# Two causal attention layers, each with output projection, residual and layer normalization

A Trainium2 kernel in raw Bass for eight cores, and a series of changes to it. Each change is traced through the code, then its result is given.

The kernel runs sixteen heads of causal attention twice, first with one shared key and value and then with per-head ones, and closes each pass with an output projection, a residual and a layer norm. Each head takes twenty steps: TensorE forms scores in `s_ps`, ScalarE exponentiates them into four rotating `pt` tiles, GpSimd masks the diagonal blocks, VectorE sums them in `acc`, and TensorE accumulates values in `c_ps`. Projections for the next head are a generator that `feed` advances by cost units, using two PSUM banks `pj` in turn, with `stats` and `shift` inserted to set the exponential's bias. All SBUF addresses are fixed by hand, and rows are reused between phases. Order between engines comes from semaphore tokens: each emitted item waits on a list of (semaphore, count) pairs, and most raise their engine's or their transfer's own semaphore.

## The inputs

The reference program's inputs, by name, type and shape, before any split over the cores:

~~~text
L0_attn_x: float32 [8, 2048, 2048]
L0_attn_Wqkv_w: float32 [2304, 2048]
L0_attn_Wqkv_b: float32 [2304]
L0_attn_out_w: float32 [2048, 2048]
L0_attn_out_b: float32 [2048]
L0_ffn_Wa: float32 [2048, 6144]
L0_ffn_Wp: float32 [2048, 2048]
L0_ffn_w_std: float32 [16]
L0_ffn_w_rec: float32 [16]
~~~

## The kernel

This version passes the check below.

~~~python
import math
import contextlib
from collections import deque
import numpy as np
import concourse.bass as bass
import concourse.mybir as mybir
from concourse.bass_utils import run_bass_kernel_spmd
F32 = mybir.dt.float32
BF16 = mybir.dt.bfloat16
AF = mybir.ActivationFunctionType
ALU = mybir.AluOpType
AX = mybir.AxisListType
S = 2048
D = 2048
H = 16
NCH = D // 128
NJ = S // 128
NW = S // 512
ISQ = 1.0 / math.sqrt(128.0)
EPS = 1e-5
ENGINES = ("tensor", "vector", "scalar", "gpsimd", "sync")
CONST0 = 16928
A0 = 20288
B0 = A0 + 65536
WS0 = B0 + 65536
WV0 = WS0 + 3 * 4096
X0 = WV0 + 8192
class Prog:
    def __init__(self, nc):
        self.nc = nc
        self.items = {e: [] for e in ENGINES}
        self.counts = {}
    def tok(self, name):
        return (name, self.counts[name])
    def sem(self, name):
        self.counts.setdefault(name, 0)
        return name
    def do(self, eng, fn, waits=(), inc=None, inc_by=1):
        flat = []
        for t in waits:
            if t is None:
                continue
            if isinstance(t, list):
                flat.extend(x for x in t if x is not None)
            else:
                flat.append(t)
        tokv = None
        if inc is not None:
            self.sem(inc)
            self.counts[inc] += inc_by
            tokv = (inc, self.counts[inc])
        self.items[eng].append((fn, flat, inc, inc_by))
        return tokv
    def pe(self, fn, waits=(), inc=True):
        return self.do("tensor", fn, waits=waits, inc="mm" if inc else None)
    def ve(self, fn, waits=()):
        return self.do("vector", fn, waits=waits, inc="ve")
    def ac(self, fn, waits=()):
        return self.do("scalar", fn, waits=waits, inc="ac")
    def gp(self, fn, waits=()):
        return self.do("gpsimd", fn, waits=waits, inc="gp")
    def dma(self, eng, sem, out_ap, in_ap, waits=(), **kw):
        def fn(e, out_ap=out_ap, in_ap=in_ap, kw=kw):
            return e.dma_start(out_ap, in_ap, **kw)
        return self.do(eng, fn, waits=waits, inc=sem, inc_by=16)
    def emit(self):
        nc = self.nc
        with contextlib.ExitStack() as es:
            handles = {n: es.enter_context(nc.semaphore(n)) for n in self.counts}
            with nc.Block() as block:
                for eng_name in ENGINES:
                    items = self.items[eng_name]
                    if not items:
                        continue
                    def body(eng, items=items):
                        waited = {}
                        for fn, waits, inc, inc_by in items:
                            for (sname, val) in waits:
                                if waited.get(sname, 0) < val:
                                    eng.wait_ge(handles[sname], val)
                                    waited[sname] = val
                            ins = fn(eng)
                            if inc is not None:
                                ins.then_inc(handles[inc], inc_by)
                    getattr(block, eng_name)(body)
def head_steps():
    out = []
    for w in range(NW):
        for p in range(2 * w):
            out.append((w, "full", 2 * p))
        out.append((w, "a", 4 * w))
        out.append((w, "b", 4 * w + 2))
    return out
STEPS = head_steps()
NST = len(STEPS)
WIN_END = [max(i for i, s in enumerate(STEPS) if s[0] == w) for w in range(NW)]
WIN_BEG = [min(i for i, s in enumerate(STEPS) if s[0] == w) for w in range(NW)]
def pieces(w, kind, chunk):
    if kind == "full":
        return [(chunk, 0, 0, 512), (chunk + 1, 0, 512, 512)]
    if kind == "a":
        return [(chunk, 0, 0, 512), (chunk + 1, 128, 512, 384)]
    return [(chunk, 256, 0, 256), (chunk + 1, 384, 256, 128)]
def build_program():
    nc = bass.Bass("TRN2", target_bir_lowering=False)
    x_d = nc.dram_tensor("x", [S, D], F32, kind="ExternalInput")
    xT_d = nc.dram_tensor("xT", [NW, 128, NCH, 512], F32, kind="ExternalInput")
    wq_d = nc.dram_tensor("wq", [18, 128, NCH * 128], F32, kind="ExternalInput")
    bqk_d = nc.dram_tensor("bqk", [128, 18], F32, kind="ExternalInput")
    bv_d = nc.dram_tensor("bv", [128, 128], F32, kind="ExternalInput")
    wo_d = nc.dram_tensor("wo", [4, H, 128, 512], F32, kind="ExternalInput")
    bo_d = nc.dram_tensor("bo", [128, D], F32, kind="ExternalInput")
    wqk_d = nc.dram_tensor("wqk", [H, 2, 128, NCH * 128], F32, kind="ExternalInput")
    wv_d = nc.dram_tensor("wv", [H // 2, 128, NCH * 256], F32, kind="ExternalInput")
    wp_d = nc.dram_tensor("wp", [4, H, 128, 512], F32, kind="ExternalInput")
    csel_d = nc.dram_tensor("csel", [128, H], F32, kind="ExternalInput")
    wrec_d = nc.dram_tensor("wrecb", [128, H], F32, kind="ExternalInput")
    out_d = nc.dram_tensor("out", [S, D], F32, kind="ExternalOutput")
    x2_d = nc.dram_tensor("x2_res", [S, D], F32, kind="Internal")
    rr_d = nc.dram_tensor("rr_res", [2 * H, NW, 512], F32, kind="Internal")
    P = Prog(nc)
    def at(name, shape, dt, off):
        return nc.alloc_sbuf_tensor_at(name, shape, dt, offset=off)
    cpos = [CONST0]
    def const(name, shape, dt):
        size = 4 if dt == F32 else 2
        for n in shape[1:]:
            size *= n
        off = cpos[0]
        cpos[0] += (size + 31) // 32 * 32
        assert cpos[0] <= A0
        return at(name, shape, dt, off)
    bqk = const("bqk_sb", [128, 18], F32)
    bqs = const("bqs", [128, H], F32)
    bv = const("bv_sb", [128, 128], F32)
    strip = const("strip", [128, 224], BF16)
    csel = const("csel_sb", [128, H], F32)
    wrecb = const("wrec_sb", [128, H], F32)
    colk = const("colk", [128, H], F32)
    colq = const("colq", [128, H], F32)
    m01 = const("m01", [128, H], F32)
    ltmp = const("ltmp", [128, NCH * 8], F32)
    mhat = [const(f"mhat{i}", [128, 1], F32) for i in range(2)]
    identf = const("identf", [128, 128], F32)
    mbias = [const(f"mbias{i}", [128, 1], F32) for i in range(2)]
    lsum = [const(f"lsum{i}", [128, 1], F32) for i in range(2)]
    lsq = [const(f"lsq{i}", [128, 1], F32) for i in range(2)]
    lnm = [const(f"lnm{i}", [128, 1], F32) for i in range(2)]
    lms = [const(f"lms{i}", [128, 1], F32) for i in range(2)]
    lvar = [const(f"lvar{i}", [128, 1], F32) for i in range(2)]
    lrec = [const(f"lrec{i}", [128, 1], F32) for i in range(2)]
    linv = [const(f"linv{i}", [128, 1], F32) for i in range(2)]
    bufA = at("bufA", [128, H * S], BF16, A0)
    bufB = at("bufB", [128, H * S], BF16, B0)
    ws = [at(f"ws{i}", [128, NCH * 128], BF16, WS0 + 4096 * i) for i in range(3)]
    wk1 = at("wk1", [128, NCH * 128], BF16, WV0)
    wv1 = at("wv1", [128, NCH * 128], BF16, WV0 + 4096)
    wv2 = at("wv2", [128, NCH * 256], BF16, WV0)
    def row(name, off, cols, dt):
        return at(name, [128, cols], dt, X0 + off)
    kT = row("kT", 0, S, BF16)
    v1 = row("v1", 4096, S, BF16)
    q1 = [row(f"q1_{i}", 8192 + 4096 * i, S, BF16) for i in range(2)]
    pt1 = [row(f"pt1_{i}", 16384 + 2048 * i, 1024, BF16) for i in range(4)]
    acc1 = row("acc1", 32768, 1024, F32)
    hi1 = row("hi1", 36864, 512, BF16)
    lo1 = row("lo1", 37888, 512, BF16)
    cf1 = [row(f"cf1_{i}", 38912 + 2048 * i, 512, F32) for i in range(5)]
    cf1.append(row("cf1_5", 55296, 512, F32))
    rb1 = [row(f"rb1_{i}", 49152 + 2048 * i, 512, F32) for i in range(2)]
    r41 = row("r41", 53248, 512, F32)
    zs = [row(f"z{i}", 8192 * i, D, F32) for i in range(4)]
    x2bf = [row(f"x2bf{i}", 32768 + 4096 * i, D, BF16) for i in range(2)]
    sqs = row("sqs", 40960, 512, F32)
    bo = at("bo_sb", [128, D], F32, WV0)
    k2 = [row("k2_0", 0, S, BF16), row("k2_1", 20480, S, BF16)]
    q2 = [row("q2_0", 4096, S, BF16), row("q2_1", 24576, S, BF16)]
    v2 = [row(f"v2_{i}", 8192 + 4096 * i, S, BF16) for i in range(3)]
    pt2 = [row(f"pt2_{i}", 28672 + 2048 * i, 1024, BF16) for i in range(4)]
    acc2 = row("acc2", 36864, 1024, F32)
    hi2 = row("hi2", 40960, 512, BF16)
    lo2 = row("lo2", 41984, 512, BF16)
    cf2 = [row(f"cf2_{i}", 43008 + 2048 * i, 512, F32) for i in range(5)]
    rb2 = [row("rb2", 53248, 512, F32)]
    r42 = row("r42", 55296, 512, F32)
    root = contextlib.ExitStack()
    def ps(name, cols):
        return root.enter_context(nc.psum_tensor(name, [128, cols], F32))
    s_ps = [ps("s_ps0", 1024), ps("s_ps1", 1024)]
    pj = [ps("pj0", 512), ps("pj1", 512)]
    c_ps = ps("c_ps", 512)
    l_ps = ps("l_ps", 512)
    banks = [pj[0][:, :], pj[1][:, :], s_ps[0][:, 0:512], s_ps[0][:, 512:1024],
             s_ps[1][:, 0:512], s_ps[1][:, 512:1024], c_ps[:, :], l_ps[:, :]]
    bank_free = [None] * 8
    pj_free = [None, None]
    pj_turn = [0]
    def next_pj():
        b = pj_turn[0] % 2
        pj_turn[0] += 1
        return b
    tok_small = [P.dma("sync", "ini0", bqk[:, :], bqk_d[:, :]),
                 P.dma("sync", "ini1", bv[:, :], bv_d[:, :])]
    tok_cs = P.dma("sync", "ini2", csel[:, :], csel_d[:, :])
    tok_wr = P.dma("sync", "ini3", wrecb[:, :], wrec_d[:, :])
    xT3 = bufB[:, :].rearrange("p (c s) -> p c s", c=NCH)
    tok_x = {}
    def load_x(w, parts):
        n = NCH // parts
        for i in range(parts):
            t = P.dma("gpsimd", f"xt{w}_{i}", xT3[:, i * n:(i + 1) * n, w * 512:(w + 1) * 512],
                      xT_d[w, :, i * n:(i + 1) * n, :])
            for c in range(i * n, (i + 1) * n):
                tok_x[(w, c)] = t
    tok_wk = P.dma("gpsimd", "lwk", wk1[:, :], wq_d[16, :, :])
    load_x(0, 4)
    tok_wv = P.dma("gpsimd", "lwv", wv1[:, :], wq_d[17, :, :])
    ws_tok = [None] * 3
    ws_tok[0] = P.dma("gpsimd", "ws0", ws[0][:, :], wq_d[0, :, :])
    load_x(1, 2)
    load_x(2, 2)
    load_x(3, 2)
    for i in (1, 2):
        ws_tok[i] = P.dma("gpsimd", f"ws{i}", ws[i][:, :], wq_d[i, :, :])
    t0 = P.gp(lambda g: g.memset(identf[:, :], 0.0))
    tok_ident = P.gp(lambda g: g.affine_select(
        out=identf[:, :], in_=identf[:, :], pattern=[[-1, 128]], compare_op=ALU.not_equal,
        fill=1.0, base=0, channel_multiplier=1), waits=[t0])
    t0 = P.ve(lambda v: v.memset(strip[:, :], 0.0))
    tok_strip = P.ve(lambda v: v.memset(strip[:, 96:128], 1.0), waits=[t0])
    tok_bqs = P.ve(lambda v: v.tensor_scalar_mul(bqs[:, :], bqk[:, 0:H], ISQ), waits=tok_small)
    t0 = P.ve(lambda v: v.tensor_scalar_max(csel[:, :], csel[:, :], 1e-8), waits=[tok_cs])
    tok_m01 = P.ve(lambda v: v.tensor_single_scalar(m01[:, :], wrecb[:, :], 0.1, ALU.is_gt),
                   waits=[tok_wr])
    tok_ck = P.ac(lambda s: s.activation(colk[:, :], csel[:, :], AF.Sqrt), waits=[t0])
    tok_cq = P.ac(lambda s: s.mul(colq[:, :], colk[:, :], ISQ), waits=[tok_ck])
    def gen_proj(lhs, rhs, waits_of, evac, free_after=None):
        b = next_pj()
        tok = None
        for c in range(NCH):
            wt = waits_of(c)
            if c == 0:
                wt = wt + [pj_free[b]]
            tok = P.pe(lambda t, c=c, b=b: t.matmul(pj[b][:, :], lhs(c), rhs(c),
                                                    start=(c == 0), stop=(c == NCH - 1)),
                       waits=wt, inc=(c == NCH - 1))
            if c == NCH - 1:
                pj_free[b] = evac(pj[b], tok)
                if free_after is not None:
                    free_after(tok)
            yield 1.0
    def run(gen):
        for _ in gen:
            pass
    class Att:
        def __init__(self, tag, row0, kbuf, qbuf, vbuf, ctx, pt, acc, hi, lo, cf, rb, r4,
                     bc_at, norm_at, bc_at_last, norm_at_last, rb_last,
                     cf_last):
            self.tag, self.row0 = tag, row0
            self.bc_at, self.norm_at, self.norm_at_last = bc_at, norm_at, norm_at_last
            self.bc_at_last = bc_at_last
            self.rb_last, self.cf_last = rb_last + [r4], cf_last
            self.rb_last_free, self.cf_last_free = [], []
            self.kbuf, self.qbuf, self.vbuf, self.ctx = kbuf, qbuf, vbuf, ctx
            self.pt, self.acc, self.hi, self.lo = pt, acc, hi, lo
            self.cf, self.rb, self.r4 = cf, rb, r4
            self.k_ok, self.q_ok, self.v_ok = {}, {}, {}
            self.s_done = {}
            self.pv_done = {}
            self.mb_ok, self.mh_ok = {}, {}
            self.s_tok = {}
            self.exp_tok = {}
            self.p_ok = {}
            self.pt_pe = [None] * 4
            self.pt_ve = [None] * 4
            self.c_free = None
            self.cf_ok = {}
            self.cf_free = [None] * len(cf)
            self.hl_src_read = None
            self.hl_free = None
            self.hi_ok = None
            self.lo_ok = None
            self.fold_ok = None
            self.l_tok = {}
            self.r_tok, self.ro_tok = {}, {}
            self.rb_ok = {}
            self.rb_free = [None] * len(rb)
            self.norm_tok = {}
            self.stream = None
            self.used = 0.0
            self.inserts = deque()
            self.guard = []
            self.ctx_guard = []
            self.first_pt = []
        def feed(self, target):
            while self.used < target:
                cost = next(self.stream, None) if self.stream is not None else None
                if cost is None:
                    self.stream = None
                    cost = target - self.used
                self.used += cost
                while self.inserts and self.inserts[0][0] <= self.used:
                    self.inserts.popleft()[1]()
        def insert(self, after, fn):
            self.inserts.append((self.used + after, fn))
            self.inserts = deque(sorted(self.inserts, key=lambda e: e[0]))
        def stats(self, h):
            b = pj_turn[0] % 2
            q, k = self.qbuf(h), self.kbuf(h)
            e = h % 2
            tm = P.pe(lambda t: t.matmul(pj[b][:, 0:S // 8], q[:, 0:S:16], k[:, 0:S:8],
                                         start=True, stop=True),
                      waits=[self.q_ok[(h, w)] for w in range(NW)] +
                            [self.k_ok[(h, w)] for w in range(NW)] + [pj_free[b]])
            self.mh_ok[h] = P.ve(lambda v: v.reduce_max(mhat[e][:, :], pj[b][:, 0:S // 8],
                                                        axis=AX.X), waits=[tm])
            pj_free[b] = self.mh_ok[h]
        def shift(self, h):
            if h in self.mb_ok:
                return
            b = pj_turn[0] % 2
            e = h % 2
            tm = P.pe(lambda t: t.matmul(pj[b][:, 0:128], mhat[e][:, :].broadcast_to([128, 128]),
                                         identf[:, :], start=True, stop=True),
                      waits=[self.mh_ok[h], tok_ident, pj_free[b]])
            self.mb_ok[h] = P.ve(lambda v: v.reduce_max(mbias[e][:, :], pj[b][:, 0:128],
                                                        axis=AX.X, negate=True),
                                 waits=[tm, self.exp_tok.get((h - 1) * NST - 1)])
            pj_free[b] = self.mb_ok[h]
        def scores(self, g):
            h, i = g // NST, g % NST
            w, kind, chunk = STEPS[i]
            if i == 0:
                self.shift(h)
            sp = s_ps[g % 2]
            q, k = self.qbuf(h), self.kbuf(h)
            pcs = pieces(w, kind, chunk)
            def mm(t):
                last = None
                for (c, q0, o, n) in pcs:
                    last = t.matmul(sp[:, o:o + n], k[:, c * 128:(c + 1) * 128],
                                    q[:, w * 512 + q0:w * 512 + q0 + n], start=True, stop=True)
                return last
            self.s_tok[g] = P.pe(mm, waits=[self.q_ok[(h, w)], self.k_ok[(h, chunk // 4)],
                                            self.exp_tok.get(g - 2)] +
                                 ([bank_free[2 + 2 * (g % 2)], bank_free[3 + 2 * (g % 2)]]
                                  if g < 2 else []))
            if i in WIN_END:
                self.s_done[(h, w)] = self.s_tok[g]
            n = pcs[-1][2] + pcs[-1][3]
            b = g % 4
            pt = self.pt[b]
            self.exp_tok[g] = P.ac(lambda s: s.activation(pt[:, 0:n], sp[:, 0:n], AF.Exp,
                                                          bias=mbias[h % 2][:, :]),
                                   waits=[self.s_tok[g], self.mb_ok[h], self.pt_pe[b],
                                          self.pt_ve[b]] + (self.first_pt if g < 4 else []))
            ok = self.exp_tok[g]
            if kind != "full":
                step = pcs[1][2]
                blk = pt[:, 0:2 * step].rearrange("p (b n) -> p b n", b=2)[:, :, 0:128]
                ok = P.gp(lambda g_: g_.affine_select(
                    out=blk, in_=blk, pattern=[[0, 2], [1, 128]], compare_op=ALU.is_ge,
                    fill=0.0, base=0, channel_multiplier=-1), waits=[ok])
            self.p_ok[g] = ok
            self.sums(g)
        def sums(self, g):
            h, i = g // NST, g % NST
            w, kind, chunk = STEPS[i]
            acc = self.acc
            pt = self.pt[g % 4]
            ok = self.p_ok[g]
            first = WIN_BEG[w]
            if w == 0:
                if kind == "a":
                    t1 = P.ve(lambda v: v.tensor_copy(acc[:, 512:1024], pt[:, 0:512]),
                              waits=[ok, self.hl_src_read, self.fold_ok])
                    t = P.ve(lambda v: v.tensor_add(acc[:, 640:1024], acc[:, 640:1024],
                                                    pt[:, 512:896]), waits=[t1])
                else:
                    t1 = P.ve(lambda v: v.tensor_add(acc[:, 768:1024], acc[:, 768:1024],
                                                     pt[:, 0:256]), waits=[ok, self.acc_ok])
                    t = P.ve(lambda v: v.tensor_add(acc[:, 896:1024], acc[:, 896:1024],
                                                    pt[:, 256:384]), waits=[t1])
            elif i == first:
                self.first_tile = (pt, g % 4)
                return
            elif i == first + 1:
                p0, b0 = self.first_tile
                if kind == "full":
                    t = P.ve(lambda v: v.tensor_add(acc[:, :], p0[:, :], pt[:, :]),
                             waits=[ok, self.p_ok[g - 1], self.hl_src_read])
                else:
                    raise AssertionError
                self.pt_ve[b0] = t
            elif kind == "full":
                t = P.ve(lambda v: v.tensor_add(acc[:, :], acc[:, :], pt[:, :]),
                         waits=[ok, self.acc_ok])
            elif kind == "a":
                P.ve(lambda v: v.tensor_add(acc[:, 0:512], acc[:, 0:512], pt[:, 0:512]),
                     waits=[ok, self.acc_ok])
                t = P.ve(lambda v: v.tensor_add(acc[:, 640:1024], acc[:, 640:1024],
                                                pt[:, 512:896]))
            else:
                P.ve(lambda v: v.tensor_add(acc[:, 256:512], acc[:, 256:512], pt[:, 0:256]),
                     waits=[ok, self.acc_ok])
                t = P.ve(lambda v: v.tensor_add(acc[:, 896:1024], acc[:, 896:1024],
                                                pt[:, 256:384]))
            self.acc_ok = t
            self.pt_ve[g % 4] = t
            if i == WIN_END[w]:
                if w > 0:
                    t = P.ve(lambda v: v.tensor_add(acc[:, 0:512], acc[:, 0:512],
                                                    acc[:, 512:1024]), waits=[t])
                self.fold_ok = t
        def split_hi(self, w):
            src = self.acc[:, 512:1024] if w == 0 else self.acc[:, 0:512]
            self.hi_ok = P.ac(lambda s: s.copy(self.hi[:, :], src),
                              waits=[self.fold_ok, self.hl_free])
        def split_lo(self, w):
            src = self.acc[:, 512:1024] if w == 0 else self.acc[:, 0:512]
            self.lo_ok = P.ve(lambda v: v.tensor_sub(self.lo[:, :], src, self.hi[:, :]),
                              waits=[self.hi_ok, self.fold_ok, self.hl_free])
            self.hl_src_read = self.lo_ok
        def lsum(self, h, w):
            band = strip[:, 96 - 32 * w:224 - 32 * w]
            end = NW - 1 if h < H - 1 else NW - 2
            def mm(t):
                t.matmul(l_ps[:, :], band, self.hi[:, :], start=(w == 0), stop=False)
                return t.matmul(l_ps[:, :], band, self.lo[:, :], start=False, stop=(w == end))
            self.l_tok[h] = P.pe(mm, waits=[self.hi_ok, self.lo_ok, tok_strip] +
                                 ([self.r_tok.get(h - 1), bank_free[7]] if w == 0 else []))
            self.hl_free = self.l_tok[h]
        def recip(self, h):
            n = 128 if h < H - 1 else 96
            self.r_tok[h] = P.ve(lambda v: v.reciprocal(self.r4[0:n, :], l_ps[0:n, :]),
                                 waits=[self.l_tok[h], self.ro_tok.get(h - 1)])
            self.ro_tok[h] = P.dma("sync", f"{self.tag}ro", rr_d[self.row0 + h, 0:n // 32, :],
                                   self.r4[0:n:32, :], waits=[self.r_tok[h]])
        def rbuf(self, h, w):
            if h == H - 1:
                return self.rb_last[w], None
            n = (h * NW + w) % len(self.rb)
            return self.rb[n], n
        def cbuf(self, h, w):
            if h == H - 1 and self.cf_last[w] is not None:
                return self.cf_last[w], None
            n = (h * NW + w) % len(self.cf)
            return self.cf[n], n
        def bcast(self, h, w):
            rb, n = self.rbuf(h, w)
            free = self.rb_free[n] if n is not None else self.rb_last_free
            self.rb_ok[(h, w)] = P.dma("sync", f"{self.tag}bc{w}", rb[:, :],
                                       rr_d[self.row0 + h, w:w + 1, :].broadcast_to([128, 512]),
                                       waits=[self.ro_tok[h], free])
        def norm(self, h, w):
            rb, n = self.rbuf(h, w)
            cf, m = self.cbuf(h, w)
            t = P.ve(lambda v: v.tensor_mul(self.ctx[:, h * S + w * 512:h * S + (w + 1) * 512],
                                            cf[:, :], rb[:, :]),
                     waits=[self.rb_ok[(h, w)], self.cf_ok[(h, w)]] + self.ctx_guard)
            if n is not None:
                self.rb_free[n] = t
            if m is not None:
                self.cf_free[m] = t
            self.norm_tok[(h, w)] = t
        def tail(self):
            h, w = H - 1, NW - 1
            ones = strip[:, 96:97].broadcast_to([128, 128])
            def mm(t):
                t.matmul(l_ps[:, :], ones, self.hi[:, :], start=True, stop=False)
                return t.matmul(l_ps[:, :], ones, self.lo[:, :], start=False, stop=True)
            t = P.pe(mm, waits=[self.hi_ok, self.lo_ok, self.r_tok[h]])
            for i in range(NW - 1):
                self.norm(h, i)
            self.rb_ok[(h, w)] = P.ve(lambda v: v.reciprocal(self.r4[:, :], l_ps[:, :]),
                                      waits=[t, self.ro_tok[h]])
            self.norm(h, w)
        def values(self, g):
            h, i = g // NST, g % NST
            w, kind, chunk = STEPS[i]
            pt = self.pt[g % 4]
            pcs = pieces(w, kind, chunk)
            beg, end = i == WIN_BEG[w], i == WIN_END[w]
            def mm(t):
                last = None
                for n_, (c, q0, o, n) in enumerate(pcs):
                    last = t.matmul(c_ps[:, q0:q0 + n], self.vbuf(h)[:, c * 128:(c + 1) * 128],
                                    pt[:, o:o + n], start=(beg and n_ == 0),
                                    stop=(end and n_ == 1))
                return last
            t = P.pe(mm, waits=[self.p_ok[g], self.v_ok[(h, chunk)], self.v_ok[(h, chunk + 1)]] +
                     ([self.c_free, bank_free[6]] if beg else []))
            self.pt_pe[g % 4] = t
            self.pv_done[h] = t
            if end:
                cf, m = self.cbuf(h, w)
                self.c_free = P.ac(lambda s: s.copy(cf[:, :], c_ps[:, :]),
                                   waits=[t, self.cf_free[m] if m is not None else
                                          self.cf_last_free])
                self.cf_ok[(h, w)] = self.c_free
        L_AT = {4: 0, 6: 1, 12: 2}
        def side(self, g):
            h, i = g // NST, g % NST
            if i in WIN_END:
                self.split_lo(WIN_END.index(i))
            if h > 0:
                norm_at = self.norm_at if h < H - 1 else self.norm_at_last
                bc_at = self.bc_at if h < H - 1 else self.bc_at_last
                if i == 1:
                    self.recip(h - 1)
                if i in norm_at:
                    self.norm(h - 1, norm_at[i])
                if i in bc_at:
                    self.bcast(h - 1, bc_at[i])
            if h == H - 1:
                if i == 14:
                    self.recip(h)
                    for w in range(NW - 1):
                        self.bcast(h, w)
        def run(self, target):
            n = H * NST
            self.scores(0)
            for g in range(n):
                h, i = g // NST, g % NST
                if g + 1 < n:
                    self.scores(g + 1)
                if i in WIN_END:
                    self.split_hi(WIN_END.index(i))
                self.side(g)
                self.feed(target(h, i))
                self.values(g)
                if i in self.L_AT:
                    self.lsum(h, self.L_AT[i])
                if i == 0 and h > 0:
                    self.lsum(h - 1, 3)
    at1 = Att("a1", 0, lambda h: kT, lambda h: q1[h % 2], lambda h: v1, bufA, pt1, acc1, hi1,
              lo1, cf1, rb1, r41, {3: 0, 4: 1, 6: 2, 7: 3}, {6: 0, 7: 1, 9: 2, 10: 3},
              {3: 0, 4: 1, 7: 2, 9: 3}, {6: 0, 8: 1, 10: 2, 12: 3},
              [row(f"rl1_{i}", 24576 + 2048 * i, 512, F32) for i in range(3)], [None] * NW)
    def xt(c, w):
        return bufB[:, c * S + w * 512:c * S + (w + 1) * 512]
    def load_ws(n, src, tok_free):
        ws_tok[n % 3] = P.dma("gpsimd", f"ws{n % 3}", ws[n % 3][:, :], src, waits=[tok_free])
    wo_tok, wp_tok = [], []
    def load_big(buf, src, tok_free):
        return [P.dma("gpsimd", f"big{ew}",
                      buf[:, ew * H * 512:(ew + 1) * H * 512].rearrange("p (h e) -> p h e", h=H),
                      src[ew, :, :, :].rearrange("h p e -> p h e"), waits=[tok_free])
                for ew in range(4)]
    def q1_group(h, w):
        wt = ws[h % 3]
        lw = ws_tok[h % 3]
        def evac(b, tok):
            at1.q_ok[(h, w)] = P.ac(lambda s: s.activation(
                q1[h % 2][:, w * 512:(w + 1) * 512], b[:, :], AF.Identity,
                bias=bqs[:, h:h + 1], scale=ISQ),
                waits=[tok, tok_bqs, at1.s_done.get((h - 2, w))])
            return at1.q_ok[(h, w)]
        def after(tok):
            if w == NW - 1 and h + 3 < H:
                load_ws(h + 3, wq_d[h + 3, :, :], tok)
            if w == NW - 1 and h == H - 1:
                wo_tok.extend(load_big(bufB, wo_d, tok))
                load_ws(0, wqk_d[0, 0, :, :], tok)
                load_ws(1, wqk_d[0, 1, :, :], tok)
                load_ws(2, wqk_d[1, 0, :, :], tok)
        return gen_proj(lambda c: wt[:, c * 128:(c + 1) * 128], lambda c: xt(c, w),
                        lambda c: [lw, tok_x[(w, c)]], evac, after)
    def k1_group(w):
        def evac(b, tok):
            t = P.ac(lambda s: s.activation(kT[:, w * 512:(w + 1) * 512], b[:, :], AF.Identity,
                                            bias=bqk[:, 16:17]), waits=[tok] + tok_small)
            for h in range(H):
                at1.k_ok[(h, w)] = t
            return t
        return gen_proj(lambda c: wk1[:, c * 128:(c + 1) * 128], lambda c: xt(c, w),
                        lambda c: [tok_wk, tok_x[(w, c)]], evac)
    def v1_group(w):
        b = next_pj()
        t = None
        for j in range(4):
            def mm(te, j=j):
                last = None
                for c in range(NCH):
                    s0 = c * S + w * 512 + j * 128
                    last = te.matmul(pj[b][:, j * 128:(j + 1) * 128], bufB[:, s0:s0 + 128],
                                     wv1[:, c * 128:(c + 1) * 128],
                                     start=(c == 0), stop=(c == NCH - 1))
                return last
            t = P.pe(mm, waits=[tok_wv, tok_x[(w, NCH - 1)], pj_free[b]])
        o = 4 * w * 128
        t = P.ve(lambda v: v.tensor_add(
            v1[:, o:o + 512].rearrange("p (j f) -> p j f", j=4),
            pj[b][:, :].rearrange("p (j f) -> p j f", j=4),
            bv[:, :].unsqueeze(1).broadcast_to([128, 4, 128])), waits=[t] + tok_small)
        for j in range(4):
            for h in range(H):
                at1.v_ok[(h, 4 * w + j)] = t
        pj_free[b] = t
    kv_end = [None]
    for w in range(NW):
        run(k1_group(w))
        v1_group(w)
        run(q1_group(0, w))
    kv_end[0] = P.tok("mm")
    at1.stats(0)
    run(q1_group(1, 0))
    at1.shift(0)
    run(q1_group(1, 1))
    at1.used = 32.0
    def stream1():
        for h in range(1, H):
            for w in range(2 if h == 1 else 0, NW):
                for u in q1_group(h, w):
                    yield u
                if w == NW - 1:
                    at1.insert(7.0, lambda h=h: at1.stats(h))
                    at1.insert(11.5, lambda h=h: at1.shift(h))
                    yield 0.0
    at1.stream = stream1()
    LEAD1 = 36.0
    def target1(h, i):
        return 64.0 * h + LEAD1 + 64.0 * (i + 1) / NST
    ztok = [None] * 4
    tok_bo = P.dma("sync", "bo", bo[:, :], bo_d[:, :], waits=[kv_end[0], at1.v_ok[(0, NJ - 1)]])
    at1.run(target1)
    def outproj(att, ctx, wbuf, w_tok, resid, first_z, zfree, bias_tok, finish, hooks):
        turn = [0]
        state = {"zrel": [None] * 4, "sq": None}
        def next_bank():
            b = turn[0] % 8
            turn[0] += 1
            return b
        def heads(b, j, ew, hs, waits, inc):
            def mm(t):
                last = None
                for h in hs:
                    last = t.matmul(banks[b], ctx[:, h * S + j * 128:h * S + (j + 1) * 128],
                                    wbuf[:, (ew * H + h) * 512:(ew * H + h + 1) * 512],
                                    start=(h == 0), stop=(h == H - 1))
                return last
            return P.pe(mm, waits=waits, inc=inc)
        def load_z(j, waits):
            ztok[j % 4] = P.dma("sync", f"zl{j % 4}", zs[j % 4][:, :],
                                resid[j * 128:(j + 1) * 128, :], waits=waits)
        def add_bias(j):
            if bias_tok is not None:
                z = zs[j % 4]
                ztok[j % 4] = P.gp(lambda g: g.tensor_add(z[:, :], z[:, :], bo[:, :]),
                                   waits=[ztok[j % 4], bias_tok])
        def evict(b, j, ew, tok):
            z, e = zs[j % 4], j % 4 % 2
            zc = z[:, ew * 512:(ew + 1) * 512]
            cs, cq = cols(j)
            t = P.ve(lambda v: v.scalar_tensor_tensor(zc, banks[b], 1.0, zc, op0=ALU.mult,
                                                      op1=ALU.add, accum_out=cs[:, ew:ew + 1]),
                     waits=[tok, ztok[j % 4]])
            bank_free[b] = t
            state["stt"] = t
            state["sq"] = P.ac(lambda s: s.activation(sqs[:, :], zc, AF.Square,
                                                      accum_out=cq[:, ew:ew + 1]),
                               waits=[t, state["sq"]])
            state[("sq", j)] = state["sq"]
            state[("stt", j)] = t
        def cols(j):
            return zsum4[j % 4], zsq4[j % 4]
        def layernorm(j):
            e = j % 2
            z = zs[j % 4]
            cs, cq = cols(j)
            a = P.ve(lambda v: v.reduce_sum(lsum[e][:, :], cs[:, :], axis=AX.X),
                     waits=[state[("stt", j)]])
            a = P.ve(lambda v: v.tensor_scalar_mul(lnm[e][:, :], lsum[e][:, :], -1.0 / D),
                     waits=[a])
            a = P.ve(lambda v: v.tensor_scalar(lms[e][:, :], lnm[e][:, :], lnm[e][:, :], EPS,
                                               op0=ALU.mult, op1=ALU.subtract), waits=[a])
            q = P.ve(lambda v: v.reduce_sum(lsq[e][:, :], cq[:, :], axis=AX.X),
                     waits=[state[("sq", j)]])
            a = P.ve(lambda v: v.scalar_tensor_tensor(lvar[e][:, :], lsq[e][:, :], 1.0 / D,
                                                      lms[e][:, :], op0=ALU.mult,
                                                      op1=ALU.subtract), waits=[a, q])
            a = P.ve(lambda v: v.reciprocal(lrec[e][:, :], lvar[e][:, :]), waits=[a])
            a = P.ac(lambda s: s.activation(linv[e][:, :], lrec[e][:, :], AF.Sqrt), waits=[a])
            a = P.ve(lambda v: v.tensor_scalar(z[:, :], z[:, :], lnm[e][:, :], linv[e][:, :],
                                               op0=ALU.add, op1=ALU.mult), waits=[a])
            state["zrel"][j % 4] = finish(j, z, a)
        for ew in range(4):
            bs = [next_bank() for _ in range(4)]
            if ew == 0:
                for j in range(4):
                    heads(bs[j], j, 0, range(H - 1),
                          [att.norm_tok[(H - 2, NW - 1)], w_tok[0], bank_free[bs[j]]], False)
                    if j == 0:
                        att.tail()
                        for jj in first_z:
                            load_z(jj, zfree + [att.norm_tok[(H - 1, NW - 2)]])
                        bank_free[7] = att.rb_ok[(H - 1, NW - 1)]
                        for jj in range(4):
                            add_bias(jj)
                ts = [heads(bs[j], j, 0, [H - 1], [att.norm_tok[(H - 1, NW - 1)]], True)
                      for j in range(4)]
                for j in range(4):
                    evict(bs[j], j, 0, ts[j])
            else:
                for j in range(4):
                    t = heads(bs[j], j, ew, range(H), [w_tok[ew], bank_free[bs[j]]], True)
                    evict(bs[j], j, ew, t)
                    if ew == 3:
                        state[("pe", j)] = t
        for j in range(4):
            state["pe"] = state[("pe", j)]
            layernorm(j)
            if j + 4 < NJ:
                load_z(j + 4, state["zrel"][j])
                add_bias(j + 4)
        for j in range(4, NJ):
            for ew in range(4):
                b = next_bank()
                t = heads(b, j, ew, range(H), [bank_free[b]], True)
                evict(b, j, ew, t)
                state["pe"] = t
            layernorm(j)
            if j in hooks:
                hooks[j]()
            if j + 4 < NJ:
                load_z(j + 4, state["zrel"][j % 4])
                add_bias(j + 4)
        return state["zrel"], state["pe"]
    zsum4 = [const(f"zs4_{i}", [128, 4], F32) for i in range(4)]
    zsq4 = [const(f"zq4_{i}", [128, 4], F32) for i in range(4)]
    n1 = H * NST
    for i in (0, 1):
        bank_free[i] = pj_free[i]
        bank_free[2 + i] = at1.exp_tok[n1 - 2]
        bank_free[4 + i] = at1.exp_tok[n1 - 1]
    bank_free[6] = at1.c_free
    def slot(h, which):
        return (2 * h + which) % 3
    blend_ok = {}
    def blend(h):
        qt = ws[slot(h, 0)][:, :].rearrange("p (c e) -> p c e", c=NCH)[:, :, 120:128]
        kt = ws[slot(h, 1)][:, :].rearrange("p (c e) -> p c e", c=NCH)[:, :, 120:128]
        lt = ltmp[:, :].rearrange("p (c e) -> p c e", c=NCH)
        a = P.ve(lambda v: v.tensor_sub(lt, kt, qt),
                 waits=[ws_tok[slot(h, 0)], ws_tok[slot(h, 1)], tok_m01, blend_ok.get(h - 1)])
        a = P.ve(lambda v: v.tensor_scalar_mul(lt, lt, m01[:, h:h + 1]), waits=[a])
        P.ve(lambda v: v.tensor_add(qt, qt, lt), waits=[a])
        blend_ok[h] = P.ve(lambda v: v.tensor_sub(kt, kt, lt), waits=[a])
    x2t_ok = [None] * NJ
    st1 = {"bf": [None, None], "tp": [None, None]}
    def finish1(j, z, tok):
        jb = j % 2
        tok_store = P.dma("sync", f"st{j % 4}", x2_d[j * 128:(j + 1) * 128, :], z[:, :],
                          waits=[tok])
        tok_bf = P.ac(lambda s: s.copy(x2bf[jb][:, :], z[:, :]),
                      waits=[tok, st1["tp"][jb]])
        st1["tp"][jb] = P.dma(
            "sync", f"tp{jb}",
            bufA[:, :].rearrange("p (c s) -> p c s", c=NCH)[:, :, j * 128:(j + 1) * 128],
            x2bf[jb][:, :].rearrange("p (c f) -> p c f", c=NCH),
            waits=[tok_bf], transpose=True)
        x2t_ok[j] = st1["tp"][jb]
        return [tok_store, tok_bf]
    zrel1, c1_end = outproj(at1, bufA, bufB, wo_tok, x_d, range(4),
                            [at1.pv_done[H - 1], at1.acc_ok], tok_bo, finish1,
                            {8: lambda: blend(0)})
    tok_wv2 = [P.dma("gpsimd", "lwk", wv2[:, :], wv_d[0, :, :], waits=[P.tok("gp")])]
    at2 = Att("a2", H, lambda h: k2[h % 2], lambda h: q2[h % 2], lambda h: v2[h % 3], bufB, pt2,
              acc2, hi2, lo2, cf2, rb2, r42, {3: 0, 5: 1, 7: 2, 9: 3}, {5: 0, 7: 1, 9: 2, 11: 3},
              {3: 0, 6: 1, 8: 2, 10: 3}, {6: 0, 8: 1, 10: 2, 12: 3},
              [row(f"rl2_{i}", 2048 * i, 512, F32) for i in range(3)],
              [None, row("cl2", 12288, 512, F32), None, None])
    at2.ctx_guard = [c1_end]
    at2.first_pt = zrel1[0] + zrel1[1] + zrel1[2] + zrel1[3]
    pj_free[0], pj_free[1] = bank_free[0], bank_free[1]
    def x2_waits(w):
        return [x2t_ok[4 * w + j] for j in range(4)]
    zguard = {("q", 0): zrel1[0], ("k", 0): zrel1[0], ("k", 1): zrel1[2], ("q", 1): zrel1[3]}
    vguard = [zrel1[1], zrel1[1] + zrel1[2], zrel1[2]]
    def qk2_group(h, w, kind):
        which = 0 if kind == "q" else 1
        wt = ws[slot(h, which)]
        buf = (q2 if kind == "q" else k2)[h % 2]
        col = (colq if kind == "q" else colk)
        def evac(b, tok):
            prev = at2.s_done.get((h - 2, w if kind == "q" else NW - 1))
            t = P.ac(lambda s: s.activation(buf[:, w * 512:(w + 1) * 512], b[:, :], AF.Copy,
                                            scale=col[:, h:h + 1]),
                     waits=[tok, tok_cq, prev] + zguard[(kind, h % 2)])
            (at2.q_ok if kind == "q" else at2.k_ok)[(h, w)] = t
            return t
        def after(tok):
            if w == NW - 1:
                n = 2 * h + which + 3
                if n < 2 * H:
                    load_ws(n, wqk_d[n // 2, n % 2, :, :], tok)
                    if n % 2 == 1:
                        at2.insert(42.0, lambda: blend(n // 2))
                if h == H - 1 and kind == "k":
                    wp_tok.extend(load_big(bufA, wp_d, tok))
        return gen_proj(lambda c: wt[:, c * 128:(c + 1) * 128],
                        lambda c: bufA[:, c * S + w * 512:c * S + (w + 1) * 512],
                        lambda c: [blend_ok[h]] + x2_waits(w), evac, after)
    def v2_pair(g, t0):
        b = next_pj()
        tok = None
        for n in range(2 * NCH):
            tt, c = n // NCH, n % NCH
            s0 = c * S + (t0 + tt) * 128
            wt = [tok_wv2[0], x2t_ok[t0 + tt]] + ([pj_free[b]] if n == 0 else [])
            tok = P.pe(lambda t, tt=tt, c=c, s0=s0: t.matmul(
                pj[b][:, tt * 256:(tt + 1) * 256], bufA[:, s0:s0 + 128],
                wv2[:, c * 256:(c + 1) * 256], start=(c == 0), stop=(c == NCH - 1)),
                waits=wt, inc=(n == 2 * NCH - 1))
            if n == 2 * NCH - 1:
                for i in range(2):
                    h = 2 * g + i
                    src = pj[b][:, :].rearrange("p (t f) -> p t f", t=2)[:, :, i * 128:(i + 1) * 128]
                    dst = v2[h % 3][:, t0 * 128:(t0 + 2) * 128].rearrange("p (t f) -> p t f", t=2)
                    te = P.ve(lambda v, src=src, dst=dst: v.tensor_copy(dst, src),
                              waits=[tok, at2.pv_done.get(h - 3)] + vguard[h % 3])
                    at2.v_ok[(h, t0)] = te
                    at2.v_ok[(h, t0 + 1)] = te
                pj_free[b] = te
                if t0 == NJ - 2 and g + 1 < H // 2:
                    tok_wv2[0] = P.dma("gpsimd", "lwk", wv2[:, :], wv_d[g + 1, :, :], waits=[tok])
            yield 0.5
    for w in range(3):
        run(qk2_group(0, w, "q"))
    for w in range(3):
        run(qk2_group(0, w, "k"))
    for t in range(0, 12, 2):
        run(v2_pair(0, t))
    run(qk2_group(0, 3, "q"))
    run(qk2_group(0, 3, "k"))
    at2.inserts.clear()
    at2.stats(0)
    run(v2_pair(0, 12))
    at2.shift(0)
    run(v2_pair(0, 14))
    blend(1)
    def stream2():
        for h in range(1, H):
            for kind in ("q", "k"):
                for w in range(NW):
                    for u in qk2_group(h, w, kind):
                        yield u
            at2.insert(7.0, lambda h=h: at2.stats(h))
            at2.insert(11.5, lambda h=h: at2.shift(h))
            if h % 2 == 0:
                for t in range(0, NJ, 2):
                    for u in v2_pair(h // 2, t):
                        yield u
    at2.stream = stream2()
    def begin2(h):
        return 384.0 * (h // 2) + (128.0 if h % 2 else 0.0)
    def lead2(h):
        return 36.0 if h % 2 else 0.0
    def target2(h, i):
        a = begin2(h) + lead2(h)
        b = begin2(h + 1) + lead2(h + 1)
        return a + (b - a) * (i + 1) / NST
    at2.run(target2)
    for i in (0, 1):
        bank_free[i] = pj_free[i]
        bank_free[2 + i] = at2.exp_tok[n1 - 2]
        bank_free[4 + i] = at2.exp_tok[n1 - 1]
    bank_free[6] = at2.c_free
    ztok[0] = ztok[1] = ztok[2] = ztok[3] = None
    stored = [None] * 4
    def finish2(j, z, tok):
        stored[j % 4] = P.dma("sync", f"st{j % 4}", out_d[j * 128:(j + 1) * 128, :], z[:, :],
                              waits=[tok])
        return [stored[j % 4]]
    outproj(at2, bufB, bufA, wp_tok, x2_d, range(4),
            [at2.pv_done[H - 1], at2.acc_ok], None, finish2, {})
    P.do("sync", lambda e: None, waits=stored)
    P.do("gpsimd", lambda e: None, waits=stored)
    P.emit()
    root.close()
    return nc
_NC_CACHE = None
def kernel(L0_attn_x, L0_attn_Wqkv_w, L0_attn_Wqkv_b, L0_attn_out_w, L0_attn_out_b,
           L0_ffn_Wa, L0_ffn_Wp, L0_ffn_w_std, L0_ffn_w_rec):
    global _NC_CACHE
    if _NC_CACHE is None:
        _NC_CACHE = build_program()
    nc = _NC_CACHE
    f = np.float32
    x = np.ascontiguousarray(np.asarray(L0_attn_x, dtype=f))
    wqkv = np.asarray(L0_attn_Wqkv_w, dtype=f)
    bqkv = np.asarray(L0_attn_Wqkv_b, dtype=f)
    wout = np.asarray(L0_attn_out_w, dtype=f)
    wa = np.asarray(L0_ffn_Wa, dtype=f)
    wp = np.asarray(L0_ffn_Wp, dtype=f)
    wstd = np.asarray(L0_ffn_w_std, dtype=f)
    wrec = np.asarray(L0_ffn_w_rec, dtype=f)
    def chunked(a):
        n = a.shape[1]
        return np.ascontiguousarray(
            a.reshape(NCH, 128, n).transpose(1, 0, 2)).reshape(128, NCH * n)
    wqT = wqkv.T
    woT = wout.T
    nstd = H * 120
    heads = []
    for h in range(H):
        q = np.concatenate([wa[:, h * 120:(h + 1) * 120],
                            wa[:, 5888 + h * 8:5888 + (h + 1) * 8]], axis=1)
        k = np.concatenate([wa[:, nstd + h * 120:nstd + (h + 1) * 120],
                            wa[:, 6016 + h * 8:6016 + (h + 1) * 8]], axis=1)
        heads.append(np.stack([chunked(q), chunked(k)]))
    base = {
        "wq": np.stack([chunked(wqT[:, e * 128:(e + 1) * 128]) for e in range(18)]),
        "bqk": np.ascontiguousarray(bqkv.reshape(18, 128).T),
        "bv": np.ascontiguousarray(np.broadcast_to(bqkv[17 * 128:18 * 128][None, :], (128, 128))),
        "wo": np.ascontiguousarray(woT.reshape(H, 128, 4, 512).transpose(2, 0, 1, 3)),
        "bo": np.ascontiguousarray(
            np.broadcast_to(np.asarray(L0_attn_out_b, dtype=f)[None, :], (128, D))),
        "wqk": np.stack(heads),
        "wv": np.stack([chunked(wa[:, 3840 + g * 256:3840 + (g + 1) * 256])
                        for g in range(H // 2)]),
        "wp": np.ascontiguousarray(wp.reshape(H, 128, 4, 512).transpose(2, 0, 1, 3)),
        "csel": np.concatenate([np.broadcast_to(wstd[None, :], (120, H)),
                                np.broadcast_to(wrec[None, :], (8, H))], axis=0).copy(),
        "wrecb": np.ascontiguousarray(np.broadcast_to(wrec[None, :], (128, H))),
    }
    in_maps = []
    for b in range(8):
        m = dict(base)
        m["x"] = np.ascontiguousarray(x[b])
        m["xT"] = np.ascontiguousarray(
            x[b].T.reshape(NCH, 128, NW, 512).transpose(2, 1, 0, 3))
        in_maps.append(m)
    res = run_bass_kernel_spmd(nc, in_maps, core_ids=list(range(8)))
    out = np.stack([res.results[b]["out"] for b in range(8)], axis=0).astype(np.float32)
    return out
~~~

## The check

Each version is built for the chip and then run in the instruction-level simulator with its race detector on. The run must end, and the outputs must be finite and agree with the reference within bounds. A version can fail by a data race (a PSUM bank conflict among them), a semaphore race, a deadlock, NaN or inf, wrong values, a read of memory that it has not written, or a refusal by the build. The simulator fills memory that was never written with NaN and refuses most reads of bytes that still belong to an earlier tile.

## Change 1, to the kernel above

~~~diff
--- before.py
+++ after.py
@@ -614,8 +614,8 @@
                 for u in q1_group(h, w):
                     yield u
                 if w == NW - 1:
-                    at1.insert(7.0, lambda h=h: at1.stats(h))
-                    at1.insert(11.5, lambda h=h: at1.shift(h))
+                    at1.insert(6.0, lambda h=h: at1.stats(h))
+                    at1.insert(13.5, lambda h=h: at1.shift(h))
                     yield 0.0
     at1.stream = stream1()
     LEAD1 = 36.0
~~~

In stream1 the change fires at1.stats(h) one unit earlier and at1.shift(h) two units later after each head's last query projection group. Two things are to be checked: whether pj[pj_turn[0] % 2], borrowed by stats and shift, is never the bank of the projection group then open, and whether both run, stats first, before scores opens head h and reads mbias.

`at1.used` starts at 32.0 with two of head 1's four groups done, and each group yields sixteen units of 1.0, so stream1 finishes head h at 64h. The inserts lie at 64h+6 and 64h+13.5, and for h below 15 `feed` fires them at 64h+6 and 64h+14. Units 64h+1 to 64h+16 belong to q1_group(h+1, 0), whose `next_pj` has already advanced `pj_turn`, so `pj_turn[0] % 2` names the other bank at both calls. Neither call advances the turn. Each waits on `pj_free[b]` and replaces it, so the next group waits for `mb_ok[h]`. After head 15 no group is open.

`scores` opens head h in step 19 of head h-1. The feed of step 18 had target 64(h-1)+36+60.8 = 64h+32.8, past both inserts, and the sorted deque runs stats first. The `reduce_max` into mbias waits on the last exponential of head h-2 where there is one, and head h's exponentials wait on `mb_ok[h]`. Both places hold.

Verdict: it passes the check.

Result: the version passed the check.

## Change 2, to the kernel above

~~~diff
--- before.py
+++ after.py
@@ -541,12 +541,6 @@
         return bufB[:, c * S + w * 512:c * S + (w + 1) * 512]
     def load_ws(n, src, tok_free):
         ws_tok[n % 3] = P.dma("gpsimd", f"ws{n % 3}", ws[n % 3][:, :], src, waits=[tok_free])
-    wo_tok, wp_tok = [], []
-    def load_big(buf, src, tok_free):
-        return [P.dma("gpsimd", f"big{ew}",
-                      buf[:, ew * H * 512:(ew + 1) * H * 512].rearrange("p (h e) -> p h e", h=H),
-                      src[ew, :, :, :].rearrange("h p e -> p h e"), waits=[tok_free])
-                for ew in range(4)]
     def q1_group(h, w):
         wt = ws[h % 3]
         lw = ws_tok[h % 3]
@@ -560,10 +554,7 @@
             if w == NW - 1 and h + 3 < H:
                 load_ws(h + 3, wq_d[h + 3, :, :], tok)
             if w == NW - 1 and h == H - 1:
-                wo_tok.extend(load_big(bufB, wo_d, tok))
-                load_ws(0, wqk_d[0, 0, :, :], tok)
-                load_ws(1, wqk_d[0, 1, :, :], tok)
-                load_ws(2, wqk_d[1, 0, :, :], tok)
+                at1.proj_end = tok
         return gen_proj(lambda c: wt[:, c * 128:(c + 1) * 128], lambda c: xt(c, w),
                         lambda c: [lw, tok_x[(w, c)]], evac, after)
     def k1_group(w):
@@ -624,7 +615,7 @@
     ztok = [None] * 4
     tok_bo = P.dma("sync", "bo", bo[:, :], bo_d[:, :], waits=[kv_end[0], at1.v_ok[(0, NJ - 1)]])
     at1.run(target1)
-    def outproj(att, ctx, wbuf, w_tok, resid, first_z, zfree, bias_tok, finish, hooks):
+    def outproj(att, ctx, wbuf, w_tok, resid, first_z, zfree, bias_tok, finish):
         turn = [0]
         state = {"zrel": [None] * 4, "sq": None}
         def next_bank():
@@ -720,32 +711,24 @@
                 evict(b, j, ew, t)
                 state["pe"] = t
             layernorm(j)
-            if j in hooks:
-                hooks[j]()
             if j + 4 < NJ:
                 load_z(j + 4, state["zrel"][j % 4])
                 add_bias(j + 4)
         return state["zrel"], state["pe"]
     zsum4 = [const(f"zs4_{i}", [128, 4], F32) for i in range(4)]
     zsq4 = [const(f"zq4_{i}", [128, 4], F32) for i in range(4)]
+    wo_tok = [P.dma("gpsimd", f"big{ew}",
+                    bufB[:, ew * H * 512:(ew + 1) * H * 512].rearrange("p (h e) -> p h e", h=H),
+                    wo_d[ew, :, :, :].rearrange("h p e -> p h e"), waits=[at1.proj_end]) for ew in range(4)]
+    load_ws(0, wqk_d[0, 0, :, :], at1.proj_end)
+    load_ws(1, wqk_d[0, 1, :, :], at1.proj_end)
+    load_ws(2, wqk_d[1, 0, :, :], at1.proj_end)
     n1 = H * NST
     for i in (0, 1):
         bank_free[i] = pj_free[i]
         bank_free[2 + i] = at1.exp_tok[n1 - 2]
         bank_free[4 + i] = at1.exp_tok[n1 - 1]
     bank_free[6] = at1.c_free
-    def slot(h, which):
-        return (2 * h + which) % 3
-    blend_ok = {}
-    def blend(h):
-        qt = ws[slot(h, 0)][:, :].rearrange("p (c e) -> p c e", c=NCH)[:, :, 120:128]
-        kt = ws[slot(h, 1)][:, :].rearrange("p (c e) -> p c e", c=NCH)[:, :, 120:128]
-        lt = ltmp[:, :].rearrange("p (c e) -> p c e", c=NCH)
-        a = P.ve(lambda v: v.tensor_sub(lt, kt, qt),
-                 waits=[ws_tok[slot(h, 0)], ws_tok[slot(h, 1)], tok_m01, blend_ok.get(h - 1)])
-        a = P.ve(lambda v: v.tensor_scalar_mul(lt, lt, m01[:, h:h + 1]), waits=[a])
-        P.ve(lambda v: v.tensor_add(qt, qt, lt), waits=[a])
-        blend_ok[h] = P.ve(lambda v: v.tensor_sub(kt, kt, lt), waits=[a])
     x2t_ok = [None] * NJ
     st1 = {"bf": [None, None], "tp": [None, None]}
     def finish1(j, z, tok):
@@ -762,8 +745,7 @@
         x2t_ok[j] = st1["tp"][jb]
         return [tok_store, tok_bf]
     zrel1, c1_end = outproj(at1, bufA, bufB, wo_tok, x_d, range(4),
-                            [at1.pv_done[H - 1], at1.acc_ok], tok_bo, finish1,
-                            {8: lambda: blend(0)})
+                            [at1.pv_done[H - 1], at1.acc_ok], tok_bo, finish1)
     tok_wv2 = [P.dma("gpsimd", "lwk", wv2[:, :], wv_d[0, :, :], waits=[P.tok("gp")])]
     at2 = Att("a2", H, lambda h: k2[h % 2], lambda h: q2[h % 2], lambda h: v2[h % 3], bufB, pt2,
               acc2, hi2, lo2, cf2, rb2, r42, {3: 0, 5: 1, 7: 2, 9: 3}, {5: 0, 7: 1, 9: 2, 11: 3},
@@ -773,6 +755,18 @@
     at2.ctx_guard = [c1_end]
     at2.first_pt = zrel1[0] + zrel1[1] + zrel1[2] + zrel1[3]
     pj_free[0], pj_free[1] = bank_free[0], bank_free[1]
+    def slot(h, which):
+        return (2 * h + which) % 3
+    blend_ok = {}
+    def blend(h):
+        qt = ws[slot(h, 0)][:, :].rearrange("p (c e) -> p c e", c=NCH)[:, :, 120:128]
+        kt = ws[slot(h, 1)][:, :].rearrange("p (c e) -> p c e", c=NCH)[:, :, 120:128]
+        lt = ltmp[:, :].rearrange("p (c e) -> p c e", c=NCH)
+        a = P.ve(lambda v: v.tensor_sub(lt, kt, qt),
+                 waits=[ws_tok[slot(h, 0)], ws_tok[slot(h, 1)], tok_m01, blend_ok.get(h - 1)])
+        a = P.ve(lambda v: v.tensor_scalar_mul(lt, lt, m01[:, h:h + 1]), waits=[a])
+        P.ve(lambda v: v.tensor_add(qt, qt, lt), waits=[a])
+        blend_ok[h] = P.ve(lambda v: v.tensor_sub(kt, kt, lt), waits=[a])
     def x2_waits(w):
         return [x2t_ok[4 * w + j] for j in range(4)]
     zguard = {("q", 0): zrel1[0], ("k", 0): zrel1[0], ("k", 1): zrel1[2], ("q", 1): zrel1[3]}
@@ -797,7 +791,7 @@
                     if n % 2 == 1:
                         at2.insert(42.0, lambda: blend(n // 2))
                 if h == H - 1 and kind == "k":
-                    wp_tok.extend(load_big(bufA, wp_d, tok))
+                    at2.proj_end = tok
         return gen_proj(lambda c: wt[:, c * 128:(c + 1) * 128],
                         lambda c: bufA[:, c * S + w * 512:c * S + (w + 1) * 512],
                         lambda c: [blend_ok[h]] + x2_waits(w), evac, after)
@@ -825,6 +819,7 @@
                 if t0 == NJ - 2 and g + 1 < H // 2:
                     tok_wv2[0] = P.dma("gpsimd", "lwk", wv2[:, :], wv_d[g + 1, :, :], waits=[tok])
             yield 0.5
+    blend(0)
     for w in range(3):
         run(qk2_group(0, w, "q"))
     for w in range(3):
@@ -861,6 +856,9 @@
         b = begin2(h + 1) + lead2(h + 1)
         return a + (b - a) * (i + 1) / NST
     at2.run(target2)
+    wp_tok = [P.dma("gpsimd", f"big{ew}",
+                    bufA[:, ew * H * 512:(ew + 1) * H * 512].rearrange("p (h e) -> p h e", h=H),
+                    wp_d[ew, :, :, :].rearrange("h p e -> p h e"), waits=[at2.proj_end]) for ew in range(4)]
     for i in (0, 1):
         bank_free[i] = pj_free[i]
         bank_free[2 + i] = at2.exp_tok[n1 - 2]
@@ -873,7 +871,7 @@
                               waits=[tok])
         return [stored[j % 4]]
     outproj(at2, bufB, bufA, wp_tok, x2_d, range(4),
-            [at2.pv_done[H - 1], at2.acc_ok], None, finish2, {})
+            [at2.pv_done[H - 1], at2.acc_ok], None, finish2)
     P.do("sync", lambda e: None, waits=stored)
     P.do("gpsimd", lambda e: None, waits=stored)
     P.emit()
~~~

The change issues the bufB, ws and bufA weight loads after each attention run, against a saved proj_end token, and moves blend(0) from an outproj hook to after outproj. Two things are to be checked: whether each proj_end token covers every earlier reader of the buffers those loads overwrite, and whether blend_ok[0] is set, after both ws loads, before qk2_group(0, ...) asks for it.

`at1.proj_end` is the token of the last matmul of q1_group(15, 3), the final projection of stream1. xT in bufB is read only by matmuls of k1_group, v1_group and the q1 groups, and in the first pass the ws buffers only by q1 groups, none of them later on the tensor queue. The Trainium skill's page "TensorE: Matmul & The Clock Gate" states that matmuls complete in program order, so one `mm` count covers them. `at2.proj_end` comes from the "k" group of head 15, w = 3; the last v2_pair is streamed after head 14's projections, so no later projection reads bufA. Each list of four tokens is built before its outproj indexes it.

`load_ws(0, ...)` and `load_ws(1, ...)` run before outproj and set ws_tok[0] and ws_tok[1], the ones slot(0, 0) = 0 and slot(0, 1) = 1 select. blend(0) waits on both and is emitted ahead of the first `run(qk2_group(0, w, "q"))`. The lambda there looks up blend_ok[0] only while running, so the key exists and follows both loads.

Verdict: it passes the check.

Result: the version passed the check.

## Change 3, to the kernel above

~~~diff
--- before.py
+++ after.py
@@ -846,7 +846,7 @@
                     for u in qk2_group(h, w, kind):
                         yield u
             at2.insert(7.0, lambda h=h: at2.stats(h))
-            at2.insert(11.5, lambda h=h: at2.shift(h))
+            at2.insert(13.5, lambda h=h: at2.shift(h))
             if h % 2 == 0:
                 for t in range(0, NJ, 2):
                     for u in v2_pair(h // 2, t):
~~~

In stream2 the change fires at2.shift(h) 13.5 units, not 11.5, after the head's key projection ends. Two things are to be checked: whether shift(h) still runs before scores opens head h but after the last exponential that reads the same mbias has its token, and whether the pj bank it borrows is not the one held by the open v2_pair or qk2_group.

Let E be where head h's key projection ends: begin2(h) for odd h, and begin2(h)-128 for even h, whose eight v2_pairs add 8·32·0.5 = 128 units. `scores` opens head h in step 19 of head h-1. The feed of step 18 reaches E+27.8 for odd h and E+117 for even h, both past E+13.5, so shift(h) has run. It fires in step 17 of head h-1 for odd h and step 9 for even h. All twenty exponentials of head h-2 have been emitted by then, so `self.exp_tok.get((h - 1) * NST - 1)` is a real token; for h = 1 it is None, and mbias[1] was last read by at1's exponentials, whose tiles the matmuls of `values` waited for on the tensor queue ahead of shift(1)'s own matmul, on which the `reduce_max` waits.

After E the stream opens qk2_group(h+1, 0, "q") in steps of 1.0 or a v2_pair in steps of 0.5, sixteen units either way. Stats at E+7 and shift at E+14 or E+13.5 fall inside that one group. Its `next_pj` has moved the turn, so `pj_turn[0] % 2` is the other bank, and `pj_free[b]` hands it to the next group. After head 15 no group is open.

Verdict: it passes the check.

Result: the version passed the check.

## Change 4, to the kernel above

~~~diff
--- before.py
+++ after.py
@@ -797,7 +797,7 @@
                     if n % 2 == 1:
                         at2.insert(42.0, lambda: blend(n // 2))
                 if h == H - 1 and kind == "k":
-                    wp_tok.extend(load_big(bufA, wp_d, tok))
+                    at2.proj_end = tok
         return gen_proj(lambda c: wt[:, c * 128:(c + 1) * 128],
                         lambda c: bufA[:, c * S + w * 512:c * S + (w + 1) * 512],
                         lambda c: [blend_ok[h]] + x2_waits(w), evac, after)
~~~

At the end of the last head's key projection the change stores the token in at2.proj_end instead of calling load_big for wp_d. Two things are to be checked: whether wp_tok holds four tokens when the second outproj indexes w_tok, and whether a transfer fills bufA with wp_d before heads reads it as wbuf.

`wo_tok, wp_tok = [], []` creates both lists empty. The callback of q1_group extends wo_tok with the four tokens that load_big returns, but the removed line was the only one that extended wp_tok, and no line reads `at2.proj_end`. at2.run therefore ends with wp_tok at length 0, and the second outproj receives it as w_tok. At ew = 0, j = 0 the wait list `[att.norm_tok[(H - 2, NW - 1)], w_tok[0], bank_free[bs[j]]]` is formed. The norm key (14, 3) was set at step 12 of head 15, so evaluation goes on to w_tok[0] and indexes an empty list. Python raises there, while the program is still being constructed.

bufA was filled with x2T by the transposes of finish1, and no remaining transfer reads wp_d. `heads` would multiply by x2T as its wbuf and give wrong values, a second fault. It is never met, because construction stops at the index before `P.emit()` is called.

Verdict: the build refuses it.

Result: the version was refused by the build.

~~~text
IndexError: list index out of range
  line 887, in kernel: _NC_CACHE = build_program()
  line 875, in build_program: outproj(at2, bufB, bufA, wp_tok, x2_d, range(4),
  line 692, in outproj: [att.norm_tok[(H - 2, NW - 1)], w_tok[0], bank_free[bs[j]]], False)
~~~

## Change 5, on top of change 2

~~~diff
--- before.py
+++ after.py
@@ -254,11 +254,9 @@
             pass
     class Att:
         def __init__(self, tag, row0, kbuf, qbuf, vbuf, ctx, pt, acc, hi, lo, cf, rb, r4,
-                     bc_at, norm_at, bc_at_last, norm_at_last, rb_last,
-                     cf_last):
+                     bc_at, norm_at, norm_at_last, rb_last, cf_last):
             self.tag, self.row0 = tag, row0
             self.bc_at, self.norm_at, self.norm_at_last = bc_at, norm_at, norm_at_last
-            self.bc_at_last = bc_at_last
             self.rb_last, self.cf_last = rb_last + [r4], cf_last
             self.rb_last_free, self.cf_last_free = [], []
             self.kbuf, self.qbuf, self.vbuf, self.ctx = kbuf, qbuf, vbuf, ctx
@@ -442,7 +440,7 @@
             n = (h * NW + w) % len(self.rb)
             return self.rb[n], n
         def cbuf(self, h, w):
-            if h == H - 1 and self.cf_last[w] is not None:
+            if h == H - 1 and self.cf_last is not None:
                 return self.cf_last[w], None
             n = (h * NW + w) % len(self.cf)
             return self.cf[n], n
@@ -505,13 +503,12 @@
                 self.split_lo(WIN_END.index(i))
             if h > 0:
                 norm_at = self.norm_at if h < H - 1 else self.norm_at_last
-                bc_at = self.bc_at if h < H - 1 else self.bc_at_last
                 if i == 1:
                     self.recip(h - 1)
                 if i in norm_at:
                     self.norm(h - 1, norm_at[i])
-                if i in bc_at:
-                    self.bcast(h - 1, bc_at[i])
+                if i in self.bc_at:
+                    self.bcast(h - 1, self.bc_at[i])
             if h == H - 1:
                 if i == 14:
                     self.recip(h)
@@ -535,8 +532,8 @@
                     self.lsum(h - 1, 3)
     at1 = Att("a1", 0, lambda h: kT, lambda h: q1[h % 2], lambda h: v1, bufA, pt1, acc1, hi1,
               lo1, cf1, rb1, r41, {3: 0, 4: 1, 6: 2, 7: 3}, {6: 0, 7: 1, 9: 2, 10: 3},
-              {3: 0, 4: 1, 7: 2, 9: 3}, {6: 0, 8: 1, 10: 2, 12: 3},
-              [row(f"rl1_{i}", 24576 + 2048 * i, 512, F32) for i in range(3)], [None] * NW)
+              {6: 0, 8: 1, 10: 2, 12: 3},
+              [row(f"rl1_{i}", 24576 + 2048 * i, 512, F32) for i in range(3)], None)
     def xt(c, w):
         return bufB[:, c * S + w * 512:c * S + (w + 1) * 512]
     def load_ws(n, src, tok_free):
@@ -749,9 +746,9 @@
     tok_wv2 = [P.dma("gpsimd", "lwk", wv2[:, :], wv_d[0, :, :], waits=[P.tok("gp")])]
     at2 = Att("a2", H, lambda h: k2[h % 2], lambda h: q2[h % 2], lambda h: v2[h % 3], bufB, pt2,
               acc2, hi2, lo2, cf2, rb2, r42, {3: 0, 5: 1, 7: 2, 9: 3}, {5: 0, 7: 1, 9: 2, 11: 3},
-              {3: 0, 6: 1, 8: 2, 10: 3}, {6: 0, 8: 1, 10: 2, 12: 3},
+              {6: 0, 8: 1, 10: 2, 12: 3},
               [row(f"rl2_{i}", 2048 * i, 512, F32) for i in range(3)],
-              [None, row("cl2", 12288, 512, F32), None, None])
+              [row(f"cl2_{i}", 12288 + 2048 * i, 512, F32) for i in range(4)])
     at2.ctx_guard = [c1_end]
     at2.first_pt = zrel1[0] + zrel1[1] + zrel1[2] + zrel1[3]
     pj_free[0], pj_free[1] = bank_free[0], bank_free[1]
~~~

The change drops bc_at_last, so the last head broadcasts at bc_at, and gives at2 four cl2 rows for the last head's context copies. Two things are to be checked: whether each bcast into an rb1 or rb2 row is emitted after the norm that last reads that row has set rb_free, and whether load_z overwrites no cl2 row before its norm has read it.

rb1 has two rows and `rbuf` picks (4h+w) % 2, so windows 1 and 3 share rb1[1]. In head 15 of at1, `side` now broadcasts head 14 at {3: 0, 4: 1, 6: 2, 7: 3} but runs its norms at {6: 0, 8: 1, 10: 2, 12: 3}. Step 4 issues bcast(14, 1) into rb1[1], step 7 issues bcast(14, 3) into the same row, and norm(14, 1) comes only at step 8. At step 7 `rb_free[1]` is still norm(13, 3), which covers a1bc1 up to 14·16 = 224, while bcast(14, 1) raises it to 240. The skill page "DMA: Bandwidth & Descriptors" states that two DMAs through one engine are not ordered, so the writes race, and norm(14, 1) can read window 3's reciprocals. The single row of rb2 suffers likewise in at2.

cl2_3 spans 18432 to 20480, inside zs[2] at 16384 to 24576. `load_z` waits for norm(15, 2), yet norm(15, 3), the reader of cl2_3, follows it. This second fault lies in at2, after at1 has already raced.

Verdict: it fails with a data race.

Result: the version failed with a data race.

~~~text
RaceCondition: Single-core race (core 0)
WRITE(rb1_1_98) without proper synchronization with prior op WRITE(rb1_1_98) that updates a1bc1 to 240, but this WRITE only waited on a1bc1 >= 224. Both are SDMA packets (numbered per (queue, engine) ring, over the whole run, in the order their producers registered them): prior is packets on HWDGE queue of SP (qSPDynamicHW) engines 0,1,2,3,4,5,6,7,8,9,10,11,12,13,14,15 (#77 on engine 0); current is packets on HWDGE queue of SP (qSPDynamicHW) engines 0,1,2,3,4,5,6,7,8,9,10,11,12,13,14,15 (#79 on engine 0): same ring (engine 0), but no packet from #77 up to (not including) #79 carries DMB or WB, [cut]
[cut]
~~~
